# A change to a kernel

A Trainium2 kernel in raw Bass. Each change is traced through the code before it is run; then its result is given, and at the end why.

## The inputs

From the reference program:

~~~python
kernel_name = 'mk_gps_d1_gnn_r8_6fa1f9'
~~~

The reference program's inputs, by name, type and shape:

~~~text
x: float32 [6250, 512]
src: int32 [106250]
dst: int32 [106250]
edge_attr_64: float32 [106250, 64]
L0_gnn_u: float32 [1, 16]
L0_gnn_W1: float32 [576, 1024]
L0_gnn_b1: float32 [1024]
L0_gnn_W2: float32 [1024, 512]
L0_gnn_b2: float32 [512]
L0_mix_W_qkv: float32 [1536, 512]
L0_mix_b_qkv: float32 [1536]
L0_mix_W_out: float32 [512, 512]
L0_mix_b_out: float32 [512]
L0_ffn_Wg: float32 [512, 16]
L0_ffn_bg: float32 [16]
L0_ffn_We: float32 [16, 512, 512]
L0_ffn_be: float32 [16, 512]
~~~

## The kernel

This version passes the check below. Parts that the changes do not touch are left out, as marked.

~~~python
from contextlib import ExitStack
import concourse.bass as bass
from concourse import mybir
ALU = mybir.AluOpType
ACT = mybir.ActivationFunctionType
AX = mybir.AxisListType
F32 = mybir.dt.float32
F32R = mybir.dt.float32r
I32 = mybir.dt.int32
I16 = mybir.dt.int16
P = 128
TOKENS = 6250
# ... lines 13 to 15 left out
EDGES = 106250
# ... lines 17 to 30 left out
MIX_PARTS = ((0, 8), (8, FULL * CH), (FULL * CH, NG))
TABLES = 5
TROWS = 6400
ECOLS = EDIM + 1
BATCH = 8
SLOTS = 4
LEAD = 3
WHOLE = EDGES // (BATCH * P)
LEFT = [((EDGES - WHOLE * BATCH * P) // P, P), (1, EDGES % P)]
NBATCH = WHOLE + len(LEFT)
def subtiles(n):
    return [min(P, n - s) for s in range(0, n, P)]
def over_blocks(eng, unroll, body):
    looped = (FULL - 1) // unroll
    with eng.Fori(0, looped) as i:
        for k in range(unroll):
            body(i * unroll + k, k, BT, BT)
    for b in range(looped * unroll, NB):
        sizes = [BT] * FULL + [TAIL, 0]
        body(b, b % unroll, sizes[b], sizes[b + 1])
def all_blocks(eng, unroll, body):
    sizes = [BT] * FULL + [TAIL, 0]
    for b in range(NB):
        body(b, b % unroll, sizes[b], sizes[b + 1])
def landed(b, k, unroll, dmas=1):
    return (b - k) * (16 * dmas // unroll) + 16 * dmas
def later_size(b, by):
    sizes = [BT] * FULL + [TAIL] + [0] * by
    return sizes[b + by] if isinstance(b, int) else BT
# ... lines 60 to 69 stand in the diff
        assert len(counts) == NB
        self.last = first + sum(counts)
    def batches(self, b):
        at = self.first + sum(self.counts[:b])
# ... lines 74 to 79 stand in the diff
        table.setdefault(i * slots // max(1, len(work)), []).append(item)
    return table
def shape_of(g):
    if isinstance(g, int) and g >= WHOLE:
        return LEFT[g - WHOLE]
    return BATCH, P
def quads_of(g):
    m = shape_of(g)[0]
    return [(j, min(4, m - j)) for j in range(0, m, 4)]
def table_of(tile):
    return tile % (2 if tile < BATCH else 3 if tile < 2 * BATCH else TABLES)
def uses_of(t, last):
    return sum(table_of(tile) == t for tile in range(last))
class Edges:
    def __init__(self, ctx, nc, c, p_sum):
        self.c, self.p_sum = c, p_sum
        def sb(what, shape, dt=F32):
            return [ctx.enter_context(nc.sbuf_tensor(f"edge_{what}{k}", shape, dt)) for k in range(SLOTS)]
        def sem(what):
            return ctx.enter_context(nc.semaphore(f"edge_{what}"))
        self.attr = sb("attr", [P, BATCH, ECOLS])
        self.dst = sb("dst", [P, BATCH], I32)
        self.dst_all = sb("dst_all", [P, BATCH * P], I16)
        self.dst_f = sb("dst_f", [P, BATCH])
        self.later = sb("later", [P, BATCH])
        self.row_a = sb("row_a", [P, BATCH])
        self.row_b = sb("row_b", [P, BATCH])
        self.row = sb("row", [P, BATCH], I32)
        self.sums = sb("sums", [P, BATCH, ECOLS])
# ... lines 109 to 119 left out
        self.sems = self.edges_in + [self.ones_set, self.dst_step, self.dst_ready, self.selected, self.summed, self.kept,
                                     self.row_step, self.rows_ready, self.sums_free]
    def load(self, sp, g, k):
        if isinstance(g, int) and g >= NBATCH:
            return
        m, rows = shape_of(g)
        at = g * (BATCH * P) if not isinstance(g, int) else min(g, WHOLE) * BATCH * P + max(0, g - WHOLE) * LEFT[0][0] * P
# ... lines 127 to 148 left out
        m, rows = shape_of(g)
# ... lines 150 to 156 left out
        m, rows = shape_of(g)
# ... lines 158 to 169 left out
        rows = shape_of(g)[1]
# ... lines 171 to 178 left out
        rows = shape_of(g)[1]
# ... lines 180 to 186 left out
        rows = shape_of(g)[1]
        at = 2 * g + q + 1
        j0, w = quads_of(g)[q]
        cut = slice(j0, j0 + w)
        dve.wait_ge(self.selected, at)
        dve.wait_ge(self.dst_ready, g + 1)
        if q == 0:
            dve.wait_ge(self.sums_free, g + 1)
        dve.scalar_tensor_tensor(out=self.row_b[k][0:rows, cut], in0=self.later[k][0:rows, cut], scalar=1.0,
                                 in1=self.row_a[k][0:rows, cut], op0=ALU.is_equal,
                                 op1=ALU.mult).then_inc(self.row_step, 1)
        dve.wait_ge(self.row_step, at)
        dve.tensor_scalar(self.row[k][0:rows, cut], self.row_b[k][0:rows, cut], self.c.spare[0:rows, :],
                          0.0, ALU.add, ALU.add).then_inc(self.rows_ready, 1)
    def begin_pool(self, pool):
        pool.sem_inc(self.sums_free, SLOTS - 1)
    def scatter(self, pool, g, k):
        m, rows = shape_of(g)
        for j in range(m):
            tile = g * BATCH + j if g <= WHOLE else WHOLE * BATCH + LEFT[0][0] + j
            t = table_of(tile)
            if j % 4 == 0:
                pool.wait_ge(self.rows_ready, 2 * g + (j // 4 + 1))
                pool.wait_ge(self.kept, 2 * g + (j // 4 + 3))
            if uses_of(t, tile):
                pool.wait_ge(self.c.scattered[t], uses_of(t, tile) * 16)
            else:
                self.zeroed(pool, t)
            pool.indirect_dma_start(
                self.c.table[t], bass.IndirectOffsetOnAxis(ap=self.row[k][0:rows, j:j + 1], axis=0),
# ... lines 217 to 225 stand in the diff
class Weights:
    def __init__(self, ctx, nc, name, items):
        self.items = items
        self.loaded = [ctx.enter_context(nc.semaphore(f"{name}_loaded{i}")) for i in range(len(items))]
        self.hi_ready = ctx.enter_context(nc.semaphore(f"{name}_hi_ready"))
        self.lo_ready = ctx.enter_context(nc.semaphore(f"{name}_lo_ready"))
        self.sems = self.loaded + [self.hi_ready, self.lo_ready]
    def load(self, sp, first=0, last=None):
        for (src, raw, hi, lo), loaded in list(zip(self.items, self.loaded))[first:last]:
            sp.dma_start(raw, src).then_inc(loaded, 16)
    def split_hi(self, act, first=0, last=None):
        for (src, raw, hi, lo), loaded in list(zip(self.items, self.loaded))[first:last]:
            act.wait_ge(loaded, 16)
            act.activation(hi, raw, ACT.Copy).then_inc(self.hi_ready, 1)
    def split_lo(self, dve, first=0, last=None):
        for i, (src, raw, hi, lo) in list(enumerate(self.items))[first:last]:
            dve.wait_ge(self.hi_ready, i + 1)
            dve.tensor_tensor(lo, raw, hi.bitcast(F32), ALU.subtract).then_inc(self.lo_ready, 1)
    def wait(self, pe, count=None):
        pe.wait_ge(self.lo_ready, count or len(self.items))
def products(pe, out, left, right, first=True, last=True):
    n = 3 * len(left)
    i = 0
    for (lh, ll), (rh, rl) in zip(left, right):
        for a, c in ((lh, rh), (ll, rh), (lh, rl)):
            mm = pe.matmul(out, a, c, start=first and i == 0, stop=last and i == n - 1)
            i += 1
    return mm
class Norm:
    def __init__(self, ctx, sem_ctx, nc, c, name, banks):
        def sb(what, shape, dt=F32):
            return ctx.enter_context(nc.sbuf_tensor(f"{name}_{what}", shape, dt))
        self.sems = []
        def sem(what):
            self.sems.append(sem_ctx.enter_context(nc.semaphore(f"{name}_{what}")))
            return self.sems[-1]
# ... lines 262 to 268 left out
        self.hi.append(sb("xT_hi1", [P, CH, BT], F32R))
        self.lo.append(sb("xT_lo1", [P, CH, BT], F32R))
# ... lines 271 to 274 left out
        self.x_in = [sem(f"x_in{k}") for k in range(2)]
# ... lines 276 to 283 left out
    def load(self, sp, b, k, n):
        if n == BT:
            sp.dma_start(self.x[k][:, :, :], self.c.x[bass.ds(b * BT, n), :].rearrange("(s p) d -> p s d", p=P)
                         ).then_inc(self.x_in[k], 16)
        else:
            sp.dma_start(self.x[k][0:n, 0, :], self.c.x[bass.ds(b * BT, n), :]).then_inc(self.x_in[k], 16)
    def stats(self, dve, b, k, n, s):
        if s == 0:
            dve.wait_ge(self.x_in[k], landed(b, k, 2))
# ... lines 293 to 337 left out
    def split_hi(self, act, b, k, n, s):
        act.wait_ge(self.turned, b * CH + (s + 1))
        bank, hi, lo = self.views(k, n, s)
        act.activation(hi, bank, ACT.Copy).then_inc(self.hi_ready, 1)
    def split_lo(self, dve, b, k, n, s):
        dve.wait_ge(self.hi_ready, b * CH + (s + 1))
        bank, hi, lo = self.views(k, n, s)
        dve.tensor_tensor(lo, bank, hi.bitcast(F32), ALU.subtract
                          ).then_inc(self.split[s % len(self.split)], 1)
    def pairs(self, k, cut):
        return [(self.hi[k][:, c, cut], self.lo[k][:, c, cut]) for c in range(CH)]
    def first_on_dve(self, dve):
# ... lines 350 to 353 left out
        for s in range(CH):
            self.normalise(dve, 0, 0, BT, s)
            if s >= 1:
                self.split_lo(dve, 0, 0, BT, s - 1)
        self.split_lo(dve, 0, 0, BT, CH - 1)
class Shared:
    pass
def constants_stage(nc, c):
    with ExitStack() as ctx:
# ... lines 363 to 369 left out
        filled, shaped, converted, biases_in = [
            c.front.enter_context(nc.semaphore(name)) for name in ("filled", "shaped", "converted", "biases_in")]
# ... lines 372 to 414 left out
def project_stage(nc, c, edges):
    me = Shared()
    share = Share(EARLY, SHARE_A)
    with ExitStack() as ctx:
        def sb(what, shape, dt=F32):
            return ctx.enter_context(nc.sbuf_tensor(f"pr_{what}", shape, dt))
        def bank(what):
            return ctx.enter_context(nc.psum_tensor(f"pr_{what}", [P, BT], F32))
        def sem(what):
            return c.front.enter_context(nc.semaphore(f"pr_{what}"))
# ... lines 425 to 441 left out
        weights = Weights(c.front, nc, "pr_w", [
# ... lines 443 to 453 left out
        me.sems = norm.sems + weights.sems + [v_mm, v_bank_free, v_stored, out_mm, out_free, added, bias_v_in] + tables_zero + out_stored
# ... lines 455 to 469 left out
    def sp_program(sp):
# ... lines 471 to 479 left out
        weights.load(sp, 0, 2)
# ... lines 481 to 485 left out
        weights.load(sp, 2, 4)
# ... lines 487 to 513 left out
    def pe_program(pe):
# ... lines 515 to 520 left out
        weights.wait(pe, 2)
        def body(b, k, n, after):
            pe.wait_ge(norm.split[0], b * CH + len(subtiles(n)))
            quads = quad_at(b, k)
            for g, (kind, i) in enumerate(groups(n)):
                if kind == "v":
                    r = subtiles(n)[i]
                    pe.wait_ge(v_bank_free, b * CH + i + 1)
                    products(pe, v_bank[i % 2][0:r, :], norm.pairs(k, slice(i * P, i * P + r)),
                             [(w_hi[:, ch, 2 * DIM:W3], w_lo[:, ch, 2 * DIM:W3]) for ch in range(CH)]
                             ).then_inc(v_mm, 1)
                else:
                    e = i if kind == "qk" else QK + i
                    hi, lo = (w_hi, w_lo) if kind == "qk" else (w1_hi, w1_lo)
                    if e == QK:
                        weights.wait(pe, 4)
                    pe.wait_ge(out_free, b * OUTS + e + 1)
                    cut = slice(i * P, (i + 1) * P)
                    products(pe, out_bank[e % 2][:, 0:n], [(hi[:, ch, cut], lo[:, ch, cut]) for ch in range(CH)],
                             norm.pairs(k, slice(0, n))).then_inc(out_mm, 1)
                for quad in quads.get(g, []):
                    edges.sum_tile(pe, *quad)
                if after and 7 <= g < 7 + len(subtiles(after)):
                    norm.turn(pe, b + 1, after, g - 7, b * CH + (CH + g - 7 - 1))
        all_blocks(pe, 2, body)
    def act_program(act):
        edges.begin_act(act)
        for g in range(EARLY):
            for q in range(2):
                edges.keep(act, g, g, q)
# ... lines 551 to 557 stand in the diff
            for g, (kind, i) in enumerate(groups(n)):
                if kind != "v":
                    e = i if kind == "qk" else QK + i
                    p = e // 2
                    act.wait_ge(out_mm, b * OUTS + e + 2)
                    if e % 2 == 0:
                        act.wait_ge(out_stored[p % RING], b * (16 * OUTS // 2 // RING) + (16 * (p // RING) + 16))
                    if kind == "qk":
                        if e == 0:
                            act.wait_ge(added, b)
                        act.activation(pair[p % RING][:, e % 2, 0:n], out_bank[e % 2][:, 0:n], ACT.Sigmoid,
                                       bias=c.bias_qk[:, i:i + 1], accum_out=part[k][:, i:i + 1]).then_inc(out_free, 1)
                    else:
                        act.activation(pair[p % RING][:, e % 2, 0:n], out_bank[e % 2][:, 0:n], ACT.Copy
# ... lines 572 to 577 stand in the diff
                    if g == 7:
                        act.wait_ge(weights.lo_ready, 4)
                        act.wait_ge(out_mm, b * OUTS + 1)
                    norm.split_hi(act, b + 1, 1 - k, after, g - 7)
        all_blocks(act, 2, body)
    def dve_program(dve):
        edges.begin_dve(dve)
        dve.memset(zero[:, :], 0.0).then_inc(edges.ones_set, 1)
        for g in range(EARLY):
            for q in range(2):
                edges.select(dve, g, g, q)
                edges.rows(dve, g, g, q)
        norm.first_on_dve(dve)
# ... lines 591 to 597 stand in the diff
            for g, (kind, i) in enumerate(groups(n)):
                if b == 0 and g == 0:
                    for quad in quads.get(0, []):
                        edges.select(dve, *quad)
                for quad in next_quads(b, k, g, len(groups(n))):
                    edges.select(dve, *quad)
                if kind == "v":
                    r = subtiles(n)[i]
                    if i == 0:
                        dve.wait_ge(v_stored, b * 16 + 16)
                    dve.wait_ge(v_mm, b * CH + i + 1)
                    dve.tensor_tensor(v[0:r, i, :], v_bank[i % 2][0:r, :], bias_v[0:r, :],
                                      ALU.add).then_inc(v_bank_free, 1)
                if after and g < len(subtiles(after)):
                    norm.stats(dve, b + 1, 1 - k, after, g)
                if after and g == 4:
# ... lines 614 to 619 stand in the diff
                        norm.keep_scales(dve, b + 1, after)
                if after and 7 <= g < 7 + len(subtiles(after)):
                    norm.split_lo(dve, b + 1, 1 - k, after, g - 7)
                if kind == "h" and i == 4:
                    dve.wait_ge(out_free, b * OUTS + (2 + QK))
                    dve.wait_ge(added, b + 1)
                    dve.tensor_tensor(c.sums[:, :], c.sums[:, :], part[k][:, :], ALU.add).then_inc(added, 1)
                for quad in quads.get(g, []):
                    edges.rows(dve, *quad)
        all_blocks(dve, 2, body)
    def over(eng):
        eng.wait_ge(v_stored, 16 * NB + 16)
        for i in range(RING):
            eng.wait_ge(out_stored[i], 16 * (OUTS // 2 // RING * NB) + 16)
        eng.wait_ge(added, NB + 1)
    def zeroed(pool, t):
        pool.wait_ge(tables_zero[ZERO_AT[t]], 16 * ZERO_AT.count(ZERO_AT[t]))
    me.sp, me.pe, me.act, me.dve, me.over, me.zeroed, me.last = (
        sp_program, pe_program, act_program, dve_program, over, zeroed, share.last)
    return me
def head_matrix(dve, c, src, built):
    dve.memset(c.heads[:, :, :], 0.0).then_inc(built, 1)
    dve.wait_ge(built, 1)
    for parity in range(2):
        rows = slice(parity * HDIM, (parity + 1) * HDIM)
        for side in range(2):
            op = dve.tensor_copy(c.heads[rows, side * CH:(side + 1) * CH, 2 * side + parity::CH],
                                 src[rows, (1 - side) * CH:(2 - side) * CH].unsqueeze(2)
                                 .to_broadcast([HDIM, CH, ROWS // CH]))
# ... lines 649 to 662 left out
def norms_stage(nc, c, edges, before):
    me = Shared()
    share = Share(before.last, SHARE_B)
    sizes = [BT] * FULL + [TAIL]
    with ExitStack() as ctx:
        def sb(what, shape, dt=F32):
            return ctx.enter_context(nc.sbuf_tensor(f"nm_{what}", shape, dt))
        def bank(what):
            return ctx.enter_context(nc.psum_tensor(f"nm_{what}", [P, BT], F32))
        def sem(what):
            return c.front.enter_context(nc.semaphore(f"nm_{what}"))
        U = 3
# ... lines 675 to 687 left out
        me.sems = q_in + k_in + [built, io_mm, io_kept, turned, inverted, r_hi_ready, r_split, r_turned, r_ready,
                                 wide_mm, taken, added]
    def sp_program(sp):
        before.over(sp)
# ... lines 692 to 707 left out
    def pe_program(pe):
        before.over(pe)
# ... lines 710 to 763 left out
    def act_program(act):
        before.over(act)
# ... lines 766 to 790 left out
    def dve_program(dve):
        before.over(dve)
# ... lines 793 to 828 left out
    def over(eng):
        eng.wait_ge(added, NB + 1)
    me.sp, me.pe, me.act, me.dve, me.over, me.last = sp_program, pe_program, act_program, dve_program, over, share.last
    return me
def scale_stage(nc, c, edges, before):
    me = Shared()
    share = Share(before.last, SHARE_C)
    sizes = [BT] * FULL + [TAIL]
    with ExitStack() as ctx:
        def sb(what, shape, dt=F32):
            return ctx.enter_context(nc.sbuf_tensor(f"sc_{what}", shape, dt))
        def bank(what):
            return ctx.enter_context(nc.psum_tensor(f"sc_{what}", [P, BT], F32))
        def sem(what):
            return c.front.enter_context(nc.semaphore(f"sc_{what}"))
        U = 3
# ... lines 845 to 859 left out
        me.io_mm = io_mm
        me.sems = q_in + [built, io_mm, io_kept, turned, noted, cleared, end_dve, end_pe, end_act, c.mix_ready]
# ... lines 862 to 865 left out
    def sp_program(sp):
        before.over(sp)
# ... lines 868 to 879 left out
    def pe_program(pe):
        before.over(pe)
# ... lines 882 to 911 left out
    def act_program(act):
        before.over(act)
# ... lines 914 to 925 left out
    def dve_program(dve):
        before.over(dve)
# ... lines 928 to 968 left out
    def over(eng):
        eng.wait_ge(end_dve, 7)
    me.sp, me.pe, me.act, me.dve, me.over, me.last = sp_program, pe_program, act_program, dve_program, over, share.last
    return me
def attend_stage(nc, c, edges, before):
    me = Shared()
    share = Share(before.last, SHARE_D)
    assert share.last == NBATCH
    sizes = [BT] * FULL + [TAIL, 0]
    with ExitStack() as ctx:
        def sb(what, shape, dt=F32):
            return ctx.enter_context(nc.sbuf_tensor(f"at_{what}", shape, dt))
        def bank(what):
            return ctx.enter_context(nc.psum_tensor(f"at_{what}", [P, BT], F32))
        def sem(what):
            return c.whole.enter_context(nc.semaphore(f"at_{what}"))
# ... lines 985 to 999 left out
        x.append(sb("x1", [P, CH, DIM]))
        mix = [c.mix0, sb("mix1", [P, GROUPS, P])]
        q.append(sb("q1", [P, HEADS, BT // 2]))
        kk.append(sb("k1", [P, HEADS, BT // 2]))
        v.append(sb("v1", [P, GROUPS, HDIM]))
        done = [c.done[:, k * CH * DIM:(k + 1) * CH * DIM].rearrange("p (s d) -> p s d", s=CH) for k in range(2)]
# ... lines 1006 to 1008 left out
        weights = Weights(c.whole, nc, "at_w", [(c.w_out.rearrange("(j p) d -> p j d", p=P), x[1][:, :, :],
# ... lines 1010 to 1012 left out
        mix_in, qk_in, v_in, x_in = [[sem(f"{what}_in{k}") for k in range(2)] for what in ("mix", "qk", "v", "x")]
        kt_ready, scored, near_ready, mixed = sem("kt_ready"), sem("scored"), sem("near_ready"), sem("mixed")
# ... lines 1015 to 1017 left out
        me.mixed, me.rest_ready, me.STEPS = mixed, rest_ready, STEPS
# ... lines 1019 to 1030 left out
    def load_mix(b, eng, first, step=2):
        part = [i for i, (g0, g1) in enumerate(MIX_PARTS) if g0 <= b * CH < g1][0]
        eng.wait_ge(mix_stored[part], 16)
        rows = c.mix[b * BT:b * BT + sizes[b], :]
        for t, g in mix_loads(sizes[b])[first::step]:
            src = rows[t:t + (g - 1) * GT + 1:GT, :].rearrange("g (a h) -> a g h", a=HEADS)
            eng.dma_start(mix[b % 2][t * HEADS:(t + 1) * HEADS, 0:g, t * HEADS:(t + 1) * HEADS], src
# ... lines 1038 to 1042 left out
    def sp_program(sp):
# ... lines 1044 to 1059 left out
        def load_x(b):
            n = sizes[b]
            if n == BT:
                sp.dma_start(x[b % 2][:, :, :], c.x[block_at(b), :].rearrange("(s p) d -> p s d", p=P)
                             ).then_inc(x_in[b % 2], 16)
            else:
                sp.dma_start(x[b % 2][0:n, 0, :], c.x[block_at(b), :]).then_inc(x_in[b % 2], 16)
        sp.wait_ge(before.io_mm, EARLY_FREE)
        load_qk(0)
        weights.load(sp)
# ... lines 1070 to 1081 left out
        before.over(sp)
        load_qk(1)
        load_x(0)
        weights.wait(sp)
        for b in range(NB):
# ... lines 1087 to 1090 left out
            if b + 1 < NB:
                if b:
                    sp.wait_ge(scored, b * STEPS)
# ... lines 1094 to 1107 left out
            if b == NB - 1:
                me.preload(sp)
# ... lines 1110 to 1115 left out
    def pe_program(pe):
        def scores(b, step):
            n, u = sizes[b], step // 2
            if step % 2 == 0:
                pe.wait_ge(kt_ready, b * 2 + (u + 1))
            if b * STEPS + step:
                pe.wait_ge(near_ready, b * STEPS + step)
# ... lines 1123 to 1132 left out
            mm.then_inc(scored, 1)
        def mixing(b, step):
            n, u = sizes[b], step // 2
            both = [groups(n, step, half) for half in range(2)]
            pe.wait_ge(near_ready, b * STEPS + (step + 1))
# ... lines 1138 to 1168 left out
        for b in range(NB):
# ... lines 1170 to 1173 left out
            if sizes[b] == BT:
# ... lines 1175 to 1181 left out
                if b == 0:
                    weights.wait(pe)
# ... lines 1184 to 1196 left out
    def act_program(act):
        def by_token(b, u):
            rows, r = (P, P) if b < FULL else (HDIM, TAIL)
            act.wait_ge(qk_in[b % 2], (b // 2 + 1) * 64 if b < FULL else b // 2 * 64 + 32)
            if b:
                act.wait_ge(scored, b * STEPS - 2 + 2 * u)
            act.activation(kt[u][0:rows, 0:r, :],
                           kk[b % 2][0:rows, :, u * P:u * P + r].rearrange("d h t -> d t h"), ACT.Copy
                           ).then_inc(kt_ready, 1)
# ... lines 1206 to 1216 left out
        weights.split_hi(act)
# ... lines 1218 to 1241 left out
    def dve_program(dve):
        def neighbours(b, step):
# ... lines 1244 to 1246 left out
            dve.wait_ge(scored, b * STEPS + (step + 1))
# ... lines 1248 to 1262 left out
            op.then_inc(near_ready, 1)
# ... lines 1264 to 1269 left out
        def residual(b, i):
            s = order(sizes[b])[i]
            r = subtiles(sizes[b])[s]
            if i == 0:
                dve.wait_ge(x_in[b % 2], landings(b))
# ... lines 1275 to 1298 left out
        before.over(dve)
# ... lines 1300 to 1303 left out
        weights.split_lo(dve)
# ... lines 1305 to 1308 left out
        for b in range(NB):
# ... lines 1310 to 1314 left out
                select(quads, 1)
                rows(quads, 1)
                select(quads, 2)
                neighbours(b, 2)
                rows(quads, 2)
                select(quads, 3)
                rows(quads, 3)
                split_r(b, 0)
                split_r(b, 1)
                residual(b, 0)
                residual(b, 1)
                neighbours(b, 3)
                select(quads, 4)
                finish(b, 0)
                finish(b, 1)
                rows(quads, 4)
                neighbours(b + 1, 0)
                split_r(b, 2)
                split_r(b, 3)
                select(quads, 5)
                residual(b, 2)
                residual(b, 3)
                rows(quads, 5)
                finish(b, 2)
                finish(b, 3)
            else:
                for at in range(1, 6):
                    select(quads, at)
                    rows(quads, at)
# ... lines 1344 to 1353 stand in the diff
    with ExitStack() as ctx:
        edges = Edges(ctx, nc, c, [ctx.enter_context(nc.psum_tensor(f"edge_sum{q}", [P, BT], F32)) for q in range(2)])
        project = project_stage(nc, c, edges)
        def sb(what, shape):
            return ctx.enter_context(nc.sbuf_tensor(what, shape, F32))
        c.gate, c.weight, c.total_inv = sb("gate", [P, NG, HEADS]), sb("weight", [P, NG, HEADS]), sb("total_inv", [P, HEADS])
        c.mix0 = sb("mix0", [P, BT // GT, P])
        c.done = sb("done", [P, 2 * CH * DIM])
        c.mix_sb = c.done[:, 0:NG * HEADS * HEADS].rearrange("p (g f) -> p g f", g=NG)
        with nc.sbuf_tensor("inverse", [P, NG, 2 * HEADS], F32) as c.inverse, \
                nc.sbuf_tensor("kept", [P, CH * TOKENS], F32) as c.kept:
            norms = norms_stage(nc, c, edges, project)
# ... lines 1366 to 1372 stand in the diff
            return ctx.enter_context(nc.sbuf_tensor(f"gn_{what}", shape, dt))
        def bank(what):
            return ctx.enter_context(nc.psum_tensor(f"gn_{what}", [P, BT], F32))
        def sem(what):
            return c.whole.enter_context(nc.semaphore(f"gn_{what}"))
        AHEAD = 2
        HIDS = 4
        BANKS = 3
        SLOTS_OF = ((0, 1, 2), (3, 4, 5), (6, 7))
        AGGS = 3
        agg_raw = sb("agg_raw", [P, TABLES, CH, ECOLS])
        agg_sum = sb("agg_sum", [P, CH, ECOLS])
        agg_mean = sb("agg_mean", [P, CH, 2, EDIM])
        agg_cnt = sb("agg_cnt", [P, CH])
        agg_inv = sb("agg_inv", [P, CH])
        agg = [sb(f"agg{k}", [P, BT], F32R) for k in range(AGGS)]
        hid = [sb(f"hid{k}", [P, BT]) for k in range(HIDS)]
        x1 = [sb(f"x1_{k}", [P, DIM]) for k in range(CH)]
        raw1, mv1, std1, rstd1 = sb("raw1", [P, 6]), sb("mv1", [P, 2]), sb("std1", [P, 1]), sb("rstd1", [P, 1])
        x1n = sb("x1n", [P, DIM])
        x1nT = [sb(f"x1nT{k}", [P, CH, BT]) for k in range(2)]
        part = [sb(f"part{k}", [P, CH]) for k in range(2)]
        b1 = sb("b1", [P, JH])
        w2_lo = sb("w2_lo", [P, JH, DIM], F32R)
        h_hi0, h_lo0 = sb("h_hi0", [P, JH, BT], F32R), sb("h_lo0", [P, JH, BT], F32R)
        pre0, base0 = sb("pre0", [P, JH, BT]), sb("base0", [P, CH, DIM])
        pre1, base1 = sb("pre1", [P, JH, BT]), sb("base1", [P, CH, DIM])
        pre, base = [pre0, pre1], [base0, base1]
        w2_hi = sb("w2_hi", [P, JH, DIM], F32R)
# ... lines 1402 to 1411 left out
        weights = Weights(c.whole, nc, "gn_w", [
# ... lines 1413 to 1420 left out
        agg_turned, agg_hi_ready, agg_ready = sem("agg_turned"), sem("agg_hi_ready"), sem("agg_ready")
        h_mm, hid_ready, h_hi_ready, h_ready = sem("h_mm"), sem("hid_ready"), sem("h_hi_ready"), sem("h_ready")
        acc_mm, x1_ready, x1_stored = sem("acc_mm"), sem("x1_ready"), [sem(f"x1_stored{k}") for k in range(2)]
        raw1_ready, mv1_ready, std1_ready, rstd1_ready = sem("raw1_ready"), sem("mv1_ready"), sem("std1_ready"), sem("rstd1_ready")
        x1n_ready, x1n_turned, x1nT_ready = sem("x1n_ready"), sem("x1n_turned"), sem("x1nT_ready")
        x1nT_stored, parts_added = [sem(f"x1nT_stored{k}") for k in range(2)], sem("parts_added")
        me.hid_ready, me.x1_ready, me.x1_stored, me.x1nT_stored = hid_ready, x1_ready, x1_stored, x1nT_stored
        me.parts_added, me.x1nT_ready = parts_added, x1nT_ready
    WHOLE_BLOCKS = FULL * CH
    def preload(sp):
        sp.wait_ge(before.mixed, FULL * before.STEPS)
        weights.load(sp)
    def sp_program(sp):
        def load_pre(b, k, n):
            sp.dma_start(pre[k][:, :, 0:n], c.h_pre[:, cols(b, n)].rearrange("(j p) t -> p j t", p=P)
                         ).then_inc(pre_in[k], 16)
        def load_base(b, k, n):
            if n == BT:
                sp.dma_start(base[k][:, :, :], c.base[cols(b, n), :].rearrange("(s p) d -> p s d", p=P)
                             ).then_inc(base_in[k], 16)
            else:
                sp.dma_start(base[k][0:n, 0, :], c.base[cols(b, n), :]).then_inc(base_in[k], 16)
        def load_tables(b, n):
            for t in range(TABLES):
                if n == BT:
                    sp.dma_start(agg_raw[:, t, :, :], c.table[t][bass.ds(b * BT, n), :]
                                 .rearrange("(s p) e -> p s e", p=P)).then_inc(table_in, 16)
                else:
# ... lines 1449 to 1455 stand in the diff
        load_pre(1, 1, BT)
        sp.wait_ge(agg_step, 1)
        load_tables(1, BT)
        load_base(1, 1, BT)
        sp.dma_start(c.gate_w[:, :, :], c.w_gate.rearrange("(c p) e -> p c e", p=P)).then_inc(c.gate_in, 16)
        sp.dma_start(c.gate_b[:, :], c.b_gate.rearrange("(a e) -> a e", a=1)).then_inc(c.gate_in, 16)
        sp.wait_ge(agg_step, 5)
        load_tables(2, BT)
        def body(b, k, n, after):
            if later_size(b, 3):
                sp.wait_ge(agg_step, b * 4 + 9)
                load_tables(b + 3, later_size(b, 3))
            if later_size(b, 2):
                sp.wait_ge(hid_ready, b * JH + (JH + AHEAD))
                load_pre(b + 2, k, later_size(b, 2))
                sp.wait_ge(x1_ready, b * CH + (CH + AHEAD))
                load_base(b + 2, k, later_size(b, 2))
        all_blocks(sp, 2, body)
    def pe_program(pe):
        def turn_agg(b, n):
            pe.wait_ge(agg_step, b * 4 + 4)
            if b:
                pe.wait_ge(agg_ready, b)
            for s, r in enumerate(subtiles(n)):
                mm = pe.transpose(agg_bank[:, s * P:s * P + r],
                                  agg_mean[0:r, s, :, :].rearrange("p a e -> p (a e)"), c.ident[0:r, 0:r])
            mm.then_inc(agg_turned, 1)
        def turn_x1(b, n, s):
# ... lines 1484 to 1506 left out
        weights.wait(pe, 2)
        for j in range(BANKS):
            hidden(0, 0, BT, j)
        for j in range(JH):
            if j + BANKS < JH:
                hidden(0, 0, BT, j + BANKS)
            if j == 0:
                weights.wait(pe, 4)
# ... lines 1515 to 1535 left out
    def act_program(act):
# ... lines 1537 to 1561 left out
        act.wait_ge(before.mixed, FULL * before.STEPS)
        act.wait_ge(before.rest_ready, WHOLE_BLOCKS)
        weights.split_hi(act)
# ... lines 1565 to 1586 left out
    def dve_program(dve):
        def add_tables(b, n):
            r, ns = subtiles(n)[-1], len(subtiles(n))
            dve.wait_ge(table_in, b * (16 * TABLES) + 16 * TABLES)
# ... lines 1591 to 1623 left out
            at = b * CH + (s + 1)
            if s == 0:
                dve.wait_ge(base_in[k], landed(b, k, 2))
            dve.wait_ge(acc_mm, at)
            if b:
                dve.wait_ge(x1_stored[s % 2], (b - 1) * 32 + (s // 2 + 1) * 16)
            dve.tensor_tensor(x1[s][0:r, :], acc[s % 2][0:r, :], base[k][0:r, s, :], ALU.add
                              ).then_inc(x1_ready, 1)
            dve.wait_ge(x1_ready, at + AHEAD)
            dve.bn_stats(raw1[0:r, :], x1[s][0:r, :]).then_inc(raw1_ready, 1)
            dve.wait_ge(raw1_ready, at)
            dve.bn_aggr(mv1[0:r, :], raw1[0:r, :]).then_inc(mv1_ready, 1)
        def second_half(b, n, s):
            r = subtiles(n)[s]
            at = b * CH + (s + 1)
            dve.wait_ge(std1_ready, at)
            dve.reciprocal(rstd1[0:r, :], std1[0:r, :]).then_inc(rstd1_ready, 1)
            dve.wait_ge(rstd1_ready, at)
            dve.wait_ge(x1n_turned, b * CH + s)
            dve.tensor_scalar(x1n[0:r, :], x1[s][0:r, :], mv1[0:r, 0:1], rstd1[0:r, :],
                              ALU.subtract, ALU.mult).then_inc(x1n_ready, 1)
        def add_part(b, s):
            dve.wait_ge(x1nT_ready, b * CH + (s + 1 + AHEAD))
            dve.wait_ge(parts_added, b * CH + (s + 1))
            dve.tensor_tensor(c.token_sum[:, :], c.token_sum[:, :], part[s % 2][:, :], ALU.add
                              ).then_inc(parts_added, 1)
        dve.sem_inc(x1_ready, AHEAD)
        dve.sem_inc(hid_ready, AHEAD)
        dve.sem_inc(h_ready, HIDS)
# ... lines 1653 to 1667 stand in the diff
                add_pre(0, 0, BT, j + 2)
        add_tables(1, BT)
        divide_sums(1, BT)
        def body(b, k, n, after):
            ns = len(subtiles(n))
            ahead = later_size(b, 3)
            for s in range(CH):
                if s < ns:
                    first_half(b, k, n, s)
                if b == 0 and s == 0:
                    split_agg(1, 1, BT)
                js = SLOTS_OF[s] if after and s < len(SLOTS_OF) else ()
                for j in js[:2]:
                    add_pre(b + 1, 1 - k, after, j)
                if s < ns:
                    second_half(b, n, s)
                for i, j in enumerate(js):
                    low(b + 1, 1 - k, after, j)
                    if i + 2 < len(js):
                        add_pre(b + 1, 1 - k, after, js[i + 2])
                if b == 0 and s == 0:
                    add_tables(2, BT)
                    divide_sums(2, BT)
                if s == 1 and b:
                    add_part(b - 1, CH - 1)
                if s == 1 and later_size(b, 2):
                    split_agg(b + 2, k, later_size(b, 2))
                if 1 <= s < ns:
# ... lines 1696 to 1721 left out
    me.sp, me.pe, me.act, me.dve, me.pool, me.preload = (
        sp_program, pe_program, act_program, dve_program, pool_program, preload)
    me.AHEAD = AHEAD
    return me
def expert_stage(nc, c, before):
    me = Shared()
    with ExitStack() as ctx:
        def sb(what, shape, dt=F32):
            return ctx.enter_context(nc.sbuf_tensor(f"ex_{what}", shape, dt))
        def bank(what):
            return ctx.enter_context(nc.psum_tensor(f"ex_{what}", [P, BT], F32))
        def sem(what):
            return c.whole.enter_context(nc.semaphore(f"ex_{what}"))
        U = 4
# ... lines 1736 to 1738 left out
        done = [sb(f"done{k}", [P, CH, DIM]) for k in range(2)]
# ... lines 1740 to 1764 left out
        x_in, x1_in = [sem(f"x_in{k}") for k in range(U)], [sem(f"x1_in{k}") for k in range(U)]
        xT_hi_ready, xT_ready = sem("xT_hi_ready"), sem("xT_ready")
        y_mm, y_ready, y_done = sem("y_mm"), sem("y_ready"), sem("y_done")
    def sp_program(sp):
        def load_xT(b, k, n):
            sp.dma_start(xT[k][:, :, 0:n], c.x1n[:, cols(b, n)].rearrange("(c p) t -> p c t", p=P)
                         ).then_inc(x_in[k], 16)
# ... lines 1772 to 1777 left out
        sp.wait_ge(before.x1nT_stored[0], 16)
        sp.wait_ge(before.hid_ready, before.AHEAD + FULL * JH)
        sp.wait_ge(before.x1_ready, before.AHEAD + FULL * CH)
        load_xT(0, 0, BT)
        sp.wait_ge(gate_step, 13)
        for k in range(2):
            sp.wait_ge(before.x1_stored[k], FULL * 32 + 16 * (1 - k))
            sp.wait_ge(before.x1nT_stored[k], 16 * len(range(k, NB, 2)))
# ... lines 1786 to 1839 left out
    def act_program(act):
        def high(b, k, n):
            act.wait_ge(x_in[k], landed(b, k, U))
# ... lines 1843 to 1856 left out
    def dve_program(dve):
# ... lines 1858 to 1863 left out
        dve.wait_ge(before.parts_added, FULL * CH + 2)
# ... lines 1865 to 1912 left out
    me.sp, me.pe, me.act, me.dve, me.pool = sp_program, pe_program, act_program, dve_program, pool_program
    return me
def kernel_body(nc, c):
    with ExitStack() as ctx, ExitStack() as c.whole:
        def sb(what, shape, dt=F32):
            return ctx.enter_context(nc.sbuf_tensor(what, shape, dt))
        c.scattered = [ctx.enter_context(nc.semaphore(f"scattered{t}")) for t in range(TABLES)]
        c.passed = ctx.enter_context(nc.semaphore("passed"))
        c.front_done = ctx.enter_context(nc.semaphore("front_done"))
        c.ident = sb("ident", [P, P])
        c.eps = sb("eps", [P, 1])
        c.ones_row = sb("ones_row", [1, P])
        c.feat = sb("feat", [P, CH])
        c.expert_no = sb("expert_no", [1, EXPERTS])
        c.gain = sb("gain", [P, NB * CH])
        c.shift = sb("shift", [P, NB * CH])
        c.h_pre = nc.dram_tensor("h_pre_T", [HID, TOKENS], F32, kind="Internal").ap()
        c.mix = nc.dram_tensor("mix_rows", [TOKENS, HEADS * HEADS], F32, kind="Internal").ap()
        c.dst16 = nc.dram_tensor("dst16", [EDGES], I16, kind="Internal").ap()
        c.base = nc.dram_tensor("base_rows", [TOKENS, DIM], F32, kind="Internal").ap()
        c.token_sum = sb("token_sum", [P, CH])
        c.gate_w = sb("gate_w", [P, CH, EXPERTS])
        c.gate_b = sb("gate_b", [1, EXPERTS])
        c.gate_in = ctx.enter_context(nc.semaphore("gate_in"))
        with ExitStack() as early, ExitStack() as c.front:
            def sb2(what, shape, dt=F32):
                return early.enter_context(nc.sbuf_tensor(what, shape, dt))
            c.upper = sb2("upper", [P, P])
            c.sel = sb2("sel", [ROWS, QK, P], F32R)
            c.spare = sb2("spare", [P, 1])
            c.bias_qk = sb2("bias_qk", [P, QK])
            c.sums = sb2("sums", [P, QK])
            c.shares = sb2("shares", [P, QK])
            c.heads = sb2("heads", [P, QK, ROWS])
# ... lines 1947 to 1953 stand in the diff
        @block.sync
        def _(sp):
            for stage in stages + [gnn, expert]:
                stage.sp(sp)
        @block.tensor
        def _(pe):
            for stage in stages + [gnn, expert]:
                stage.pe(pe)
        @block.scalar
        def _(act):
            for stage in stages + [gnn, expert]:
                stage.act(act)
        @block.vector
        def _(dve):
            for stage in stages + [gnn, expert]:
                stage.dve(dve)
        @block.gpsimd
        def _(pool):
# ... lines 1972 to 1981 stand in the diff
def _layouts(inp):
    import numpy as np
    arr = {n: np.asarray(a) for n, a in inp.items()}
    w = arr["L0_mix_W_qkv"].reshape(HEADS, 3, HDIM, DIM).transpose(1, 0, 2, 3).reshape(3 * DIM, DIM)
    bq = arr["L0_mix_b_qkv"].reshape(HEADS, 3, HDIM).transpose(1, 0, 2).reshape(3 * DIM)
    out = {
        "x": arr["x"], "dst": arr["dst"], "edge_attr": arr["edge_attr_64"],
        "w_qkv": w.T, "b_qk": bq[:2 * DIM].reshape(QK, P).T, "b_v": bq[2 * DIM:],
        "w1": arr["L0_gnn_W1"], "b1": arr["L0_gnn_b1"].reshape(JH, P).T, "w2": arr["L0_gnn_W2"], "b2": arr["L0_gnn_b2"],
        "w_out": arr["L0_mix_W_out"].T, "b_out": arr["L0_mix_b_out"],
        "w_gate": arr["L0_ffn_Wg"], "b_gate": arr["L0_ffn_bg"],
        "w_exp": arr["L0_ffn_We"].reshape(EXPERTS * DIM, DIM), "b_exp": arr["L0_ffn_be"],
    }
    return {n: np.ascontiguousarray(a) for n, a in out.items()}
def build(nc, shapes):
    c = Shared()
    def given(name):
        shape, dtype = shapes[name]
        return nc.dram_tensor(f"in_{name}", shape, dtype, kind="ExternalInput").ap()
    c.x, c.dst, c.edge_attr = given("x"), given("dst"), given("edge_attr")
    c.w_qkv, c.b_qk, c.b_v = given("w_qkv"), given("b_qk"), given("b_v")
    c.w1, c.b1, c.w2, c.b2 = given("w1"), given("b1"), given("w2"), given("b2")
    c.w_out, c.b_out = given("w_out"), given("b_out")
    c.w_gate, c.b_gate = given("w_gate"), given("b_gate")
    c.w_exp, c.b_exp = given("w_exp"), given("b_exp")
    c.out = nc.dram_tensor("out", (TOKENS, DIM), F32, kind="ExternalOutput").ap()
    c.v = nc.dram_tensor("v_rows", [TOKENS, DIM], F32, kind="Internal").ap()
    c.qk = nc.dram_tensor("qk_T", [2 * DIM, TOKENS], F32, kind="Internal").ap()
# ... lines 2010 to 2012 left out
    c.table = [nc.dram_tensor(f"table{t}", [TROWS, ECOLS], F32, kind="Internal").ap() for t in range(TABLES)]
# ... lines 2014 to 2023 left out
~~~

## The check

Each version is built for the chip and then run in the instruction-level simulator with its race detector on. The run must end, and the outputs must be finite and agree with the reference within bounds. A version can fail by a data race, a semaphore race, a deadlock, NaN or inf, wrong values, a read of memory that it has not written, or a refusal by the build. The simulator fills memory that was never written with NaN and refuses most reads of bytes that still belong to an earlier tile.

## Change 1, to the kernel above

~~~diff
--- before.py
+++ after.py
@@ -60,10 +60,10 @@
 def cols(b, n):
     return bass.ds(b * BT, n)
 EARLY = 1
-SHARE_A = [5, 4, 5, 4, 5, 5, 4, 5, 5, 4, 5, 5, 1]
+SHARE_A = [5, 4, 5, 4, 5, 5, 4, 5, 5, 4, 5, 3, 0]
 SHARE_B = [1, 1, 1, 1, 1, 1, 1, 1, 1, 1, 1, 1, 0]
 SHARE_C = [1, 0, 0, 1, 0, 0, 1, 0, 0, 1, 0, 0, 0]
-SHARE_D = [3, 3, 3, 3, 3, 3, 3, 3, 3, 2, 2, 0, 0]
+SHARE_D = [3, 3, 3, 3, 3, 3, 3, 3, 3, 3, 3, 1, 0]
 class Share:
     def __init__(self, first, counts):
         self.first, self.counts = first, counts
@@ -74,6 +74,14 @@
         return [(at + i, (at + i) % SLOTS) for i in range(self.counts[b])]
     def quads(self, b):
         return [(g, slot, q) for g, slot in self.batches(b) for q in range(len(quads_of(g)))]
+def runs_of(sems):
+    runs = []
+    for n in sorted(sem.num for sem in sems):
+        if runs and runs[-1].stop == n:
+            runs[-1] = range(runs[-1].start, n + 1)
+        else:
+            runs.append(range(n, n + 1))
+    return runs
 def spread(work, slots):
     table = {}
     for i, item in enumerate(work):
@@ -217,9 +225,8 @@
                 self.sums[k][0:rows, j, :], None, compute_op=ALU.add).then_inc(self.c.scattered[t], 16)
             if j == TABLES - 1:
                 pool.sem_inc(self.sums_free, 1)
-    def finish_pool(self, pool):
-        for t in range(TABLES):
-            pool.wait_ge(self.c.scattered[t], 16 * uses_of(t, WHOLE * BATCH + sum(m for m, rows in LEFT)))
+    def landed_in(self, sp, t):
+        sp.wait_ge(self.c.scattered[t], 16 * uses_of(t, WHOLE * BATCH + sum(m for m, rows in LEFT)))
     def scatter_all(self, pool):
         for g in range(NBATCH):
             self.scatter(pool, g, g % SLOTS)
@@ -551,7 +558,7 @@
         norm.deviation(act, 0, BT)
         for s in range(CH):
             norm.split_hi(act, 0, 0, BT, s)
-        weights.split_hi(act)
+        weights.split_hi(act, 0, 2)
         act.sem_inc(out_free, 2)
         def body(b, k, n, after):
             quads = quad_at(b, k)
@@ -572,6 +579,8 @@
                                        ).then_inc(out_free, 1)
                 for quad in quads.get(g, []):
                     edges.keep(act, *quad)
+                if b == 0 and g == 3:
+                    weights.split_hi(act, 2, 4)
                 if after and g == 4:
                     norm.deviation(act, b + 1, after)
                 if after and 7 <= g < 7 + len(subtiles(after)):
@@ -591,7 +600,7 @@
         norm.keep_scales(dve, 0, BT)
         dve.sem_inc(v_bank_free, 2)
         dve.memset(c.sums[:, :], 0.0).then_inc(added, 1)
-        weights.split_lo(dve)
+        weights.split_lo(dve, 0, 2)
         dve.wait_ge(bias_v_in, 16)
         def body(b, k, n, after):
             quads = quad_at(b, k)
@@ -614,6 +623,8 @@
                     norm.aggregate(dve, b + 1, 1 - k, after)
                 if after and g == 5:
                     norm.invert(dve, b + 1, after)
+                if b == 0 and g in (5, 6):
+                    weights.split_lo(dve, g - 3, g - 2)
                 if after and 6 <= g < 6 + len(subtiles(after)):
                     norm.normalise(dve, b + 1, 1 - k, after, g - 6)
                     if g == 6:
@@ -1344,10 +1355,16 @@
                 split_r(b, 0)
                 residual(b, 0)
                 finish(b, 0)
+    def begun(eng):
+        eng.wait_ge(x_in[0], 16)
+        eng.wait_ge(scored, 1)
+        eng.wait_ge(kt_ready, 1)
+        eng.wait_ge(near_ready, 1)
     def over(eng):
         eng.wait_ge(acc_free, FULL * CH + 1)
         for k in range(2):
             eng.wait_ge(stored[k], 16 * len(range(k, NB, 2)))
+    me.begun = begun
     me.sp, me.pe, me.act, me.dve, me.over, me.last = sp_program, pe_program, act_program, dve_program, over, share.last
     return me
 def front_stages(nc, c):
@@ -1366,7 +1383,7 @@
             scale = scale_stage(nc, c, edges, norms)
         attend = attend_stage(nc, c, edges, scale)
     return edges, [project, norms, scale, attend]
-def gnn_stage(nc, c, before):
+def gnn_stage(nc, c, edges, before):
     me = Shared()
     with ExitStack() as ctx:
         def sb(what, shape, dt=F32):
@@ -1449,7 +1466,10 @@
                     sp.dma_start(agg_raw[0:n, t, 0, :], c.table[t][bass.ds(b * BT, n), :]
                                  ).then_inc(table_in, 16)
         sp.wait_ge(c.front_done, 1)
+        for t in range(TABLES):
+            edges.landed_in(sp, t)
         load_tables(0, BT)
+        before.over(sp)
         sp.dma_start(b1[:, :], c.b1).then_inc(b1_in, 16)
         load_pre(0, 0, BT)
         load_base(0, 0, BT)
@@ -1653,15 +1673,15 @@
         dve.memset(c.token_sum[:, :], 0.0).then_inc(parts_added, 1)
         dve.wait_ge(before.mixed, FULL * before.STEPS)
         weights.split_lo(dve, 0, 2)
+        before.over(dve)
+        weights.split_lo(dve, 2, 4)
         dve.wait_ge(c.front_done, 1)
         add_tables(0, BT)
         divide_sums(0, BT)
-        weights.split_lo(dve, 2, 3)
         split_agg(0, 0, BT)
         dve.wait_ge(b1_in, 16)
         add_pre(0, 0, BT, 0)
         add_pre(0, 0, BT, 1)
-        weights.split_lo(dve, 3, 4)
         for j in range(JH):
             low(0, 0, BT, j)
             if j + 2 < JH:
@@ -1947,7 +1967,7 @@
             constants_stage(nc, c)
             edges, stages = front_stages(nc, c)
         project, norms, scale, attend = stages
-        gnn = gnn_stage(nc, c, attend)
+        gnn = gnn_stage(nc, c, edges, attend)
         attend.preload = gnn.preload
         expert = expert_stage(nc, c, gnn)
         block = ctx.enter_context(nc.Block())
@@ -1972,10 +1992,9 @@
             edges.begin_pool(pool)
             edges.zeroed = project.zeroed
             edges.scatter_all(pool)
-            attend.over(pool)
-            for sem in project.sems + norms.sems + scale.sems + edges.sems:
-                pool.sem_clear(sem)
-            edges.finish_pool(pool)
+            attend.begun(pool)
+            for numbers in runs_of(project.sems + norms.sems + scale.sems + edges.sems):
+                pool.sem_clear(numbers)
             pool.sem_inc(c.front_done, 1)
             for stage in (gnn, expert):
                 stage.pool(pool)
~~~

### Trace

1. Inventory of the diff, in order.
 - SHARE_A and SHARE_D: batch counts per block.
 - `runs_of`: groups semaphore numbers into ranges.
 - `finish_pool` becomes `landed_in(sp, t)`: waits on `scattered[t]`.
 - Project stage, ACT: `split_hi` is cut into (0,2) before the blocks and (2,4) at b=0, g=3.
 - Project stage, DVE: `split_lo` is cut into (0,2) before, then item 2 at g=5 and item 3 at g=6.
 - Attend gains `begun`, with waits on `x_in[0]`, `scored`, `kt_ready`, `near_ready`.
 - `gnn_stage` takes `edges`. SP waits `front_done`, then `scattered`, loads the tables, then runs `before.over(sp)`.
 - GNN stage, DVE: `before.over(dve)`, then `split_lo(dve, 2, 4)` ahead of `front_done`.
 - Pool: `begun` replaces `over`, clears go by range, and the scatter wait is gone.

2. Share totals. WHOLE = 106250 // 1024 = 103. The remainder of 778 edges gives LEFT = [(6,128),(1,10)], so NBATCH = 105. The new A sums to 54, B to 12, C to 4, D to 34. With EARLY = 1 that is 105, which satisfies `assert share.last == NBATCH`. Each list keeps 13 entries, equal to NB. D starts at 71: block 0 holds 71..73, block 10 holds 101..103, block 11 holds 104, block 12 none. `quads_of(103)` has two quads, `quads_of(104)` one. `spread` with empty work returns an empty table. The body of `next_quads` is left out. The counts agree.

3. Project weights. Does deferring items 2 and 3 starve someone? PE needs `weights.wait(pe, 2)` first: ACT gives hi_ready 2 and DVE lo_ready 2 before their blocks. PE needs 4 only at `e == QK`, the first h group, which follows all the qk groups. DVE at g=5 waits hi_ready 3, and at g=6 waits 4; ACT gives both at g=3. ACT at g=4 runs `deviation`, which DVE's g=4 `aggregate` feeds, and DVE gets there without items 2 and 3. ACT at g=7 waits lo_ready 4, given by DVE at g=6. No cycle appears in the printed lines.

4. Are raw weights overwritten before DVE's later read? The late buffers `xT_hi1` and `xT_lo1` are the likely hosts of raw data; the item list is left out. ACT writes `hi[1]` at g=7 only after `weights.lo_ready` 4. DVE writes `lo[1]` at g=7, after its own item 3 at g=6 and after ACT's hi_ready. The new DVE lines sit ahead of `normalise` at g=6. The semaphores keep one incrementing engine each and ascending item order, so a count still names its items. The SP lines for x[1] are left out; nothing printed ties x[1] to lo_ready.

5. The clears. Can a wait or increment on a cleared semaphore still be outstanding? Pool comes out of `scatter_all` having waited at g=104 for rows_ready 2*104+1 = 209 and kept 2*104+3 = 211. Those come from DVE and ACT work in attend block 11. DVE's rows wait on selected, dst_ready, sums_free and row_step ahead of that increment. ACT's keep follows PE's sums. So PE, ACT and DVE are all deep inside attend, past project, norms and scale. `begun` adds near_ready 1, scored 1 and kt_ready 1.

6. SP in the same question. `x_in[0] >= 16` comes from `load_x(0)`, issued after `before.over(sp)`, so SP has passed scale's end_dve wait. Later SP waits on printed lines are `scored` and the mix semaphores. `mix_stored` is not in scale's list; where `c.mix_ready` is waited for is left out. `load` returns at once for g >= 105. For sums_free, increments are Pool's own, and the last DVE wait on it precedes rows_ready 209. Attend's semaphores live in `c.whole` and are not cleared.

7. `runs_of`. For numbers 40,41,42,45 it yields range(40,43) and range(45,46), only listed numbers. No gap is swallowed, so `scattered`, `front_done` and attend's semaphores are untouched. Whether `sem_clear` takes a range is builder behaviour that no line shows.

8. Scatter completion. Pool now signals front_done with scatters possibly in flight. The Trainium skill's page on DMA says a DMA that reads what an earlier one wrote must wait for the full completion count. SP waits `16 * uses_of(t, 831)` for all five tables before `load_tables(0)`. Tile 830 is the last, 824+6+0, so the count is complete. That closes the DRAM side.

9. SBUF side: do GNN tensors overlay scatter sources that are still being read? Edge `row` and `sums` sit low in the front region: attr 8320, dst 128, dst_all 8192, small ones, sums 8320 bytes, after about 5.8 KB of early tensors. `x1`, `raw1`, `mv1`, `std1`, `rstd1` and `x1n` may overlap them, but they are written behind the work on table data, and `table_in` follows `landed_in`. The newly early write is `split_lo(2,4)`, which by name goes to `w2_lo`. Ahead of it stand agg_raw 5200, agg_sum 1040, agg_mean 2048, agg 6144, hid 8192, x1 8192, x1n 2048 and x1nT 16384: it starts near 49 KB, beyond sums at about 31 KB. Attend's own readers are closed by `before.over(dve)`, a line earlier. The item tuples themselves are left out.

10. `load_tables(0)` precedes `before.over(sp)`, while attend's tail may still run. agg_raw takes 5*4*65*4 = 5200 bytes at the start of the freed region. There stood upper 512, sel 4096, spare, bias_qk, sums, shares and heads, all from `early`, with Edges buffers behind. The users of the tensors from `early` are edges, project, norms and scale, and their uses of these tensors all ended before front_done. Attend's tensors come after Edges, so agg_raw does not reach them.

11. Who used front_done as proof of attend's end? SP loads pre, base and b1 after `before.over(sp)`, which waits for both `stored` counts, so base rows are in DRAM. DVE has `before.over` before agg_sum. PE's `turn_agg` waits `agg_step`, behind DVE. ACT's `split_hi` already stood on mixed and rest_ready; its later lines are left out. DVE's wait for hi_ready 4 needs ACT only, and `over` needs attend only, so no loop forms.

12. Forecast. The riskiest new access is the table load into agg_raw while attend's tail runs; it is closed by `landed_in`, `front_done` and the position of agg_raw in the early region. The next is the clear before attend ends, closed by rows_ready 209, kept 211 and `begun`. Residual risk lies in the left-out SP waits and item lists, where a semaphore race or data race could hide. The printed lines point to a pass.

Verdict before the run: it passes the check (chance of passing: 77 in 100).

### Result

The version passed the check. It also gave the right result on a Trainium2 chip.

## Why change 1 passed

A near version failed with a data race:

~~~text
RaceCondition: Single-core race (core 0)
WRITE(gn_w2_lo) without proper synchronization with prior op READ(done) that updates at_stored0 to 112, but this WRITE only waited on at_stored0 >= 96. The prior op is SDMA packets on HWDGE queue of SP (qSPDynamicHW) engines 0,1 (#798 on engine 0).
Prior Instruction I-1474 :  SP DMACopy wait:S[at_acc_free]>=49 out=[dt.float32@base_rows_set+3145728:[[512, 106], [1, 512]]] in=[dt.float32@done_set:[[4096, 106], [1, 512]]] queue=qSPDynamicHW mode=Copy oob_is_err=True cce_op=AluOpType.bypass single_packet=False ant_dge_precooked=True  update:S[at_stored0]+=16
[cut]
~~~

From that version to this one:

~~~diff
--- before.py
+++ after.py
@@ -1673,5 +1673,7 @@
         dve.memset(c.token_sum[:, :], 0.0).then_inc(parts_added, 1)
         dve.wait_ge(before.mixed, FULL * before.STEPS)
-        weights.split_lo(dve)
+        weights.split_lo(dve, 0, 2)
+        before.over(dve)
+        weights.split_lo(dve, 2, 4)
         dve.wait_ge(c.front_done, 1)
         add_tables(0, BT)
~~~

The place most easily broken is the early split of the second-layer weights on DVE. `gn_w2_lo` shares SBUF bytes with attend's `done`, and SP's stores to `base_rows` read `done` by DMA. The wait `before.mixed >= FULL * before.STEPS` does not show that those stores have landed.

The near version ran `weights.split_lo(dve)` for all four items straight after that wait. Its message gives the gap: the write was ordered only after `at_stored0 >= 96`, six stores, while the tail store of 106 rows (I-1474) raises it to 112.

The passing version splits only items 0 and 1 there. It then calls `before.over(dve)`, which waits for `acc_free` at 12*4+1 = 49 and `stored[0]` at 16*7 = 112, and only then splits items 2 and 3. That these two items write `gn_w2_lo` is likely; the item list is not printed.

In the kernel before the change, items 2 and 3 came after `front_done`, which Pool raised only after `attend.over(pool)`.

The message supplies the missing order. The Trainium skill's DMA page supplies the rule: only the full completion count shows that a DMA has finished with its data.

The trace in hindsight. The forecast was right. No conclusion here is false, but two statements are too narrow. Step 6 lists only `scored` and the mix semaphores as SP's later printed waits, yet `weights.wait(sp)` is printed too; it waits on attend's own `lo_ready`, which is made in `c.whole` and not cleared. Step 11 says hi_ready 4 "needs ACT only", yet ACT's `split_hi` also waits for `loaded`, which SP's `preload` raises. Step 9 decided it: "Attend's own readers are closed by `before.over(dve)`, a line earlier", the line that the near version lacks. It did not name `done` or the count 112, and step 12 ranked the table load and the clear as riskier than this write.

Steps 4, 6, 9 and 11 rested partly on left-out item lists, SP waits or ACT lines. The pass settles, for the build, that `sem_clear` takes a range (step 7). In the simulator it settles that the left-out SP waits in step 6 do not race with the earlier clear. The chip run gave the right result, which does not by itself prove every order.

To carry over. When an engine's write is moved ahead of a stage-end signal, find which older buffer shares its bytes and check that the wait before it covers the last DMA reading that buffer, the tail block's store included, by its full count.
